# A change to a kernel

A Trainium2 kernel in raw Bass. Each change is traced through the code before it is run; then its result is given, and at the end why.

## The inputs

From the reference program:

~~~python
kernel_name = 'mk_prb_d1_jaxref_r8_52eec8'
~~~

The reference program's inputs, by name, type and shape:

~~~text
L0_attn_x: float32 [8, 1024, 128]
L0_attn_W_qkv: float32 [128, 384]
L0_attn_W_o: float32 [128, 128]
L0_ffn_centroids: float32 [8, 128]
L0_ffn_ln_g: float32 [8, 128]
L0_ffn_ln_b: float32 [8, 128]
L0_ffn_w1: float32 [8, 512, 128]
L0_ffn_b1: float32 [8, 512]
L0_ffn_w2: float32 [8, 128, 512]
L0_ffn_b2: float32 [8, 128]
~~~

## The kernel

This version passes the check below. Parts that the changes do not touch are left out, as marked.

~~~python
import concourse.bass as bass
from concourse import mybir
from contextlib import ExitStack
F32, BF16 = mybir.dt.float32, mybir.dt.bfloat16
I32, U32 = mybir.dt.int32, mybir.dt.uint32
ALU = mybir.AluOpType
ACT = mybir.ActivationFunctionType
AX = mybir.AxisListType.X
def reach(eng, sem, value):
    if value > 0:
        eng.wait_ge(sem, value)
def moe_attention_kernel(nc, x, w_qkv, w_o, centroids, ln_g, ln_b, w1, b1, w2, b2, out):
    B, L, D = x.shape
    E, F, _ = w1.shape
    P = 128
    H = 16
    DK = D // H
    NCH = L // P
    NT = B * NCH
    NTOK = B * L
    HALF = B // 2
    NQ = NT // HALF
    G = 4
    J = H // G
    FC = F // P
    NS = NT + E - 1
    ROW = D + 4
    RING = 8
    ROUNDS = (NS + RING - 1) // RING
    DEEP = 16
    EPS = 1e-5
    BATCH = G * HALF
# ... lines 33 to 42 left out
    STEPS = [(0, 0, B // 2), (0, B // 2, B)] + [(c, 0, B) for c in range(1, NCH)]
    RAW = 3
    x_v = x.rearrange("b (c p) d -> p c b d", p=P)
# ... lines 46 to 50 left out
    with ctx:
        def sb(name, shape, dt=F32):
            return ctx.enter_context(nc.sbuf_tensor(name, shape, dt))
        def sem(name):
            return ctx.enter_context(nc.semaphore(name))
        S = {}
        def s(name):
            if name not in S:
                S[name] = sem(name)
            return S[name]
        def bcast(v, axis, n):
            shape = list(v.shape)
# ... lines 63 to 69 stand in the diff
        wts = xT[:, :, :].rearrange("p t k -> p (t k)")
        wqkv = sb("wqkv", [P, 3 * D])
# ... lines 72 to 74 left out
        headmask = sb("headmask", [P, P])
        gmask = sb("gmask", [P, J * DK])
        eps = sb("eps", [P, 1])
        junk = sb("junk", [P, 1])
        small = sb("small", [E * FC + 3 * E, D])
        NSM = E * FC + 3 * E
        smallT = sb("smallT", [P, 2 * 32])
        b1T = sb("b1T", [P, E * FC])
        cenT = smallT[:, E * FC:E * FC + 32]
        gT = smallT[:, E * FC + E:E * FC + 2 * E]
        b2b = sb("b2b", [P, E, D])
        lbb = sb("lbb", [P, E, D])
        stats = sb("stats", [P, 2, B, 6])
        mv = sb("mv", [P, NT, 2])
# ... lines 89 to 94 stand in the diff
        kn = sb("kn", [P, 2, HALF * D])
        sq = sb("sq", [P, HALF * D])
        kvar = sb("kvar", [P, HALF * H])
        kstd = sb("kstd", [P, HALF * H])
        krs = sb("krs", [P, HALF * H])
        vp = sb("vp", [P, HALF * D])
        vz = sb("vz", [P, 2, NC, HALF, G, PAIRS, J * DK])
# ... lines 102 to 104 left out
        SW = J * DK
        GW = 64
        state = sb("state", [P, B, GW])
        smid = sb("smid", [P, HALF, GW])
        dstate = sb("dstate", [P, NC, HALF, GW])
        smask = sb("smask", [P, GW])
        res = sb("res", [P, 2, HALF, D])
# ... lines 112 to 130 left out
        before = sb("before", [P, E, E])
# ... lines 132 to 135 left out
        fold = sb("fold", [P, FC])
        id_i = sb("id_i", [P, NT], I32)
        tmp_nt = sb("tmp_nt", [P, NT])
        tmp_nt2 = sb("tmp_nt2", [P, NT])
        top = sb("top", [P, NT])
        pos_i = sb("pos_i", [P, NT], I32)
        eid_i = sb("eid_i", [P, NS + RING], I32)
        place = sb("place", [P, NS + 1])
# ... lines 144 to 149 stand in the diff
        room = qx[:, :, :, :, :].rearrange("p a i j t -> p (a i j t)")
        ht = room[:, 0:2 * F].rearrange("p (a f) -> p a f", a=2)
        ye = room[:, 2 * F:2 * F + DEEP * D].rearrange("p (k d) -> p k d", d=D)
        yb = room[:, 2 * F + DEEP * D:2 * F + DEEP * D + 2 * D].rearrange("p (a d) -> p a d", a=2)
        BANK = 512
        sc = ctx.enter_context(nc.psum_tensor("sc", [P, G * BANK], F32))
        SC = [sc[:, g * BANK:(g + 1) * BANK] for g in range(G)]
        banks = [ctx.enter_context(nc.psum_tensor(f"bank{i}", [P, BANK], F32)) for i in range(4)]
        FA, FB, Y = banks[0], banks[1], banks[2:4]
        RANK = HALF * GW
        def own_columns(up, par, c):
            v = vz[CH * up:CH * (up + 1), par, c, 0, 0, 0, 2 * DK * up:2 * DK * up + DK]
            return bass.AP(tensor=vz, offset=v.offset,
                           ap=[[2 * NC * HALF * G * PAIRS * SW, CH], [PAIRS * SW, HALF * G], [SW + DK, PAIRS], [1, DK]])
        def values_of(up, c):
            return vp[CH * c:CH * (c + 1), :].rearrange("p (q j d) -> p q j d", j=J, d=DK)[:, :, 2 * up:2 * up + 2, :]
        def by_act(h):
            return 1 if h < ROUTED else 0
        def inner(k):
            return SC[2 + k % 2] if k else FA
# ... lines 170 to 175 left out
            eng.load(regs, eid_i[0:1, RING * i:RING * i + RING + 4])
            return [eng.snap(r, min_val=0, max_val=E - 1) for r in regs]
# ... lines 178 to 196 stand in the diff
                reach(sp, s("b1_fold"), e - RAW + 1)
                sp.dma_start(w1raw[:, e % RAW, :, :], w1.rearrange("e (c p) d -> p e c d", p=P)[:, e, :, :])\
                  .then_inc(s(f"w_in{e % RAW}"), 16)
                sp.dma_start(w2raw[:, e % RAW, :], w2.rearrange("e d f -> d e f")[:, e, :])\
                  .then_inc(s(f"w_in{e % RAW}"), 16)
            def fill_tails():
                sp.wait_ge(s("zero_ready"), 2)
                sp.dma_start(slots_d[E * RT * P:(E * RT + 1) * P, :], empty[:, :]).then_inc(s("tails"), 16)
                sp.wait_ge(s("tail_ready"), 1)
                regs = [sp.alloc_register(f"tail{e}") for e in range(E)]
                sp.load(regs, tail_i[0:1, 0:E])
# ... lines 208 to 224 stand in the diff
                sp.wait_ge(s("res_ready"), n + 1)
                sp.dma_start(out_v[:, c, half * HALF:(half + 1) * HALF, :], res[:, half, :, :])\
                  .then_inc(s(f"attn_out{half}"), 16)
            for n in range(NQ - 1):
                if n + 3 < NCH:
# ... lines 230 to 236 stand in the diff
                    sp.dma_start(b2b[:, :, :], b2.partition_broadcast(P)).then_inc(s("b2_in"), 16)
                if 3 <= n < 3 + RAW:
# ... lines 239 to 243 left out
            tiles = [sp.alloc_register(f"tile{j}") for j in range(RING)]
            def load_slots(i):
                last = min(RING, NS - RING * i)
                sp.load(tiles[0:last], place_i[0:1, RING * i:RING * i + last])
                for j in range(last):
# ... lines 249 to 252 left out
                    sp.dma_start(xs[:, a, :], slots_v[:, bass.ds(tile, 1), :]).then_inc(s(f"se_in{a}"), 16)
            sp.wait_ge(s("eid_ready"), 1)
            sp.wait_ge(s("tails"), 16 * (E + 1))
            for a in range(2):
                sp.wait_ge(s(f"scattered{a}"), 16 * NT // 2)
# ... lines 258 to 262 left out
            for a in range(DEEP):
                sp.wait_ge(s(f"out_done{a}"), 16 * ((NS - a + DEEP - 1) // DEEP))
        @block.gpsimd
        def _(pool):
            pool.memset(ident[:, :], 0.0).then_inc(s("pool_c"), 1)
            pool.memset(causal[:, :], 1.0).then_inc(s("pool_c"), 1)
            pool.memset(headmask[:, :], 1.0).then_inc(s("pool_c"), 1)
# ... lines 270 to 276 left out
            hm = headmask[:, :].rearrange("p (h d) -> p h d", d=DK)
            pool.affine_select(out=hm, in_=hm, compare_op=ALU.is_ge, fill=0.0, base=0,
                               pattern=[[-DK, H], [0, DK]], channel_multiplier=1).then_inc(s("pool_m"), 1)
# ... lines 280 to 282 left out
            pool.affine_select(out=hm, in_=hm, compare_op=ALU.is_ge, fill=0.0, base=DK - 1,
                               pattern=[[DK, H], [0, DK]], channel_multiplier=-1).then_inc(s("pool_m"), 1)
# ... lines 285 to 287 left out
            pool.iota(id_i[:, :].rearrange("p (c b) -> p c b", b=B), [[P, NCH], [L, B]], base=0,
                      channel_multiplier=1).then_inc(s("pool_m"), 1)
            pool.iota(tail0_i[:, :], [[RT * P, E]], base=0, channel_multiplier=0).then_inc(s("pool_m"), 1)
# ... lines 291 to 309 stand in the diff
                if n == 0:
                    pool.wait_ge(s("vz_zero0"), NC)
# ... lines 312 to 317 left out
            def mask_scores(h):
                pool.wait_ge(s("se_sb"), h + 1)
                pv = pr[:, h % 2, 0, :].rearrange("p (j t) -> p j t", t=CH)
                pool.tensor_tensor(pv, pv, bcast(causal[:, :], 1, PAIR * TW // CH), ALU.mult).then_inc(s("pr_even"), 1)
            def send_rows(count):
                for t in range(sent[0], min(NT, sent[0] + count)):
                    if t % BATCH == 0:
                        pool.wait_ge(s("route_done"), t // BATCH + 1)
                        pool.wait_ge(s("rows_done"), t // BATCH + 1)
                    pool.indirect_dma_start(slots_d, bass.IndirectOffsetOnAxis(ap=pos_i[:, t:t + 1], axis=0),
                                            rows[:, t, :], None)\
                        .then_inc(s(f"scattered{t % 2}"), 16)
                    sent[0] = t + 1
            def state_middle(n):
                half = n % 2
# ... lines 333 to 336 left out
                else:
                    pool.tensor_tensor(smid[:, :, :], state[:, half * HALF:(half + 1) * HALF, :], dstate[:, 0, :, :],
                                       ALU.add).then_inc(s("smid_ready"), 1)
            def state_end(n):
                half = n % 2
# ... lines 342 to 344 left out
                pool.tensor_tensor(state[:, half * HALF:(half + 1) * HALF, :], smid[:, :, :], dstate[:, 1, :, :],
                                   ALU.add).then_inc(s("state_ready"), 1)
# ... lines 347 to 371 stand in the diff
                send_rows(1)
                if h % 2 == 0:
                    pool.wait_ge(s("av_ps"), h)
                    send_rows(1)
                    if n + 1 < NQ:
                        pool.wait_ge(s("q_ps"), n + 2)
                        send_rows(1)
                elif n + 1 < NQ:
# ... lines 380 to 387 stand in the diff
                pool.wait_ge(s(f"attn_out{half}"), 16 * NCH)
            def scatter_out(k):
                a = k % DEEP
                pool.wait_ge(s("ye_ready"), k + 1)
                pool.indirect_dma_start(out_rows,
                                        bass.IndirectOffsetOnAxis(ap=xs[:, a, D + 2:D + 3].bitcast(U32), axis=0),
                                        ye[:, a, :], None, bounds_check=NTOK - 1, oob_is_err=False,
                                        compute_op=ALU.add).then_inc(s(f"out_done{a}"), 16)
# ... lines 396 to 398 left out
        def _(act):
            def ln_root(st):
                c, lo, hi = STEPS[st]
                act.wait_ge(s("mv_ready"), st + 1)
                if c >= 2:
# ... lines 404 to 417 stand in the diff
                                     bank[:, :].rearrange("p (i t) -> p i t", t=P), ACT.Copy).then_inc(s("xT_sb"), 1)
            def affT_copy(b):
                act.wait_ge(s("affT_ps"), b + 1)
                reach(act, s("aff_ps"), b)
                nc.scalar.activation(affT[:, :], Y[0][:, :], ACT.Copy).then_inc(s("affT_sb"), 1)
            def q_expand(n, j):
                if j == 0:
                    act.wait_ge(s("q_ps"), n + 1)
                    reach(act, s("sc_ps"), 2 * (n - 1))
                ins = nc.scalar.activation(qx[:, n % 2, :, j, :], FA[:, :].rearrange("p (i t) -> p i t", t=P), ACT.Copy,
                                           scale=gmask[:, j * DK:j * DK + 1])
# ... lines 429 to 433 left out
            def k_square(n):
                act.wait_ge(s("kn_sb"), n + 1)
                reach(act, s("kvar_ready"), n)
                nc.scalar.activation(sq[:, :], kn[:, n % 2, :], ACT.Square).then_inc(s("sq_ready"), 1)
# ... lines 438 to 444 stand in the diff
                tiles = slice(b * BATCH, (b + 1) * BATCH)
                nc.scalar.activation(tmp_nt2[:, tiles], tmp_nt[:, tiles], ACT.Sqrt, bias=eps[:, 0:1])\
                    .then_inc(s("std2_ready"), 1)
            def score_copy(h):
                act.wait_ge(s("sc_ps"), h + 1)
                reach(act, s("av_ps"), h - 1)
                nc.scalar.activation(pr[:, h % 2, 0, :], SC[0], ACT.Copy).then_inc(s("se_sb"), 1)
# ... lines 452 to 463 left out
            def small_copy():
                act.wait_ge(s("small_ps"), 1)
                nc.scalar.activation(smallT[:, 0:NSM], Y[1][:, 0:NSM], ACT.Copy).then_inc(s("small_sb"), 1)
# ... lines 467 to 470 left out
            def kn_copy(n):
                act.wait_ge(s("kn_ps"), n + 1)
                reach(act, s("ds_ps"), n - 1)
                nc.scalar.activation(kn[:, n % 2, :], FB[:, :], ACT.Copy).then_inc(s("kn_sb"), 1)
            def y_copy(n):
                act.wait_ge(s("av_ps"), 2 * n + 2)
                reach(act, s("out_ps"), n - 1)
                nc.scalar.activation(y[:, n % 2, :], Y[n % 2][:, :], ACT.Copy).then_inc(s("y_sb"), 1)
            def w1_copy(e):
                act.wait_ge(s("w1_ps"), e + 1)
                nc.scalar.activation(wts[:, WE * e:WE * e + F], FA[:, :], ACT.Copy, scale=gT[:, e:e + 1])\
                    .then_inc(s("w1_sb"), 1)
            def w2_copy(e):
                act.wait_ge(s("w2_ps"), e + 1)
                act.wait_ge(s("v_ps"), 2 * e + 2)
# ... lines 486 to 501 stand in the diff
            values_across(0)
            for h in range(NH):
                n = h // 2
                more = n + 1 < NQ
                norm = n + 1 < NCH
# ... lines 507 to 511 left out
                if h % 2 == 0:
                    if more:
                        kT_copy(n + 1)
                    if norm:
                        ln_root(n + 2)
                    if n:
                        y_copy(n - 1)
# ... lines 519 to 526 stand in the diff
                    if more:
                        k_root(n + 1)
# ... lines 529 to 536 left out
                    if norm:
                        xT_copy(2 * n + 2, FA)
                        xT_copy(2 * n + 3, FB)
                    elif n - 7 < E:
                        w1_copy(n - 7)
# ... lines 542 to 547 stand in the diff
                act.wait_ge(s("sex_ps"), k + 1)
                reach(act, s("h_ps"), k - 1)
                nc.scalar.activation(xsT[:, k % 2, :], SC[k % 2][:, 0:P], ACT.Copy).then_inc(s("sex_sb"), 1)
# ... lines 551 to 554 left out
            def se_relu(k, e):
                act.wait_ge(s("h_ps"), k + 1)
                reach(act, s("d_ps"), k - 1)
                for c in range(FC):
                    last = nc.scalar.activation(ht[:, k % 2, c * P:(c + 1) * P], inner(k)[:, c * P:(c + 1) * P],
                                                ACT.Relu, bias=b1T[:, bass.ds(e * FC + c, 1)])
# ... lines 561 to 590 left out
        def _(dve):
            chain = [0]
            def link(ins):
                chain[0] += 1
                ins.then_inc(s("dve_chain"), 1)
                dve.wait_ge(s("dve_chain"), chain[0])
            nc.vector.memset(eps[:, :], EPS).then_inc(s("eps_ready"), 1)
# ... lines 598 to 602 left out
            for e in range(E):
                nc.vector.memset(desc[:, e:e + 1], float(E - e))
                nc.vector.memset(before[:, e, e:E], 0.0)
# ... lines 606 to 619 stand in the diff
                c, lo, hi = STEPS[st]
                dve.wait_ge(s("stats_done"), st + 1)
                for b in range(lo, hi):
                    last = nc.vector.bn_aggr(mv[:, c * B + b, :], stats[:, c % 2, b, :])
                last.then_inc(s("mv_ready"), 1)
            def ln_inverse(st):
                c, lo, hi = STEPS[st]
                dve.wait_ge(s("std_ready"), st + 1)
                nc.vector.reciprocal(rstd[:, c * B + lo:c * B + hi], std[:, c % 2, lo:hi]).then_inc(s("rstd_ready"), 1)
                dve.wait_ge(s("rstd_ready"), st + 1)
            def ln_shift(st):
# ... lines 631 to 664 stand in the diff
                nc.vector.tensor_copy(kT[:, n % 2, :], FB[:, :]).then_inc(s("kT_sb"), 1)
            def kn_copy(n):
                dve.wait_ge(s("kn_ps"), n + 1)
                reach(dve, s("ds_ps"), n - 1)
# ... lines 669 to 679 stand in the diff
                reach(dve, s("ds_ps"), n)
                reach(dve, s("vz_own"), n)
                reach(dve, s("vz_across"), n)
                nc.vector.tensor_tensor(vp[:, :].rearrange("p (q d) -> p q d", d=DK),
                                        bank[:, :].rearrange("p (q d) -> p q d", d=DK), bcast(krs[:, :], 2, DK),
                                        ALU.mult).then_inc(s("v_sb"), 1)
            def score_mask(h):
                dve.wait_ge(s("sc_ps"), h + 1)
                reach(dve, s("av_ps"), h - 1)
                a = by_act(h)
                for b in range(PAIR if h == NH - 1 else 1):
                    w = slice(b * TW, (b + 1) * TW) if h == NH - 1 else slice(0, PAIR * TW)
                    j = (w.stop - w.start) // CH
                    nc.vector.tensor_tensor(pr[:, h % 2, a:G, w].rearrange("p g (j t) -> p g j t", t=CH),
                                            sc[:, a * BANK:G * BANK].rearrange("p (g w) -> p g w", w=BANK)[:, :, w]
                                            .rearrange("p g (j t) -> p g j t", t=CH),
                                            bcast(bcast(causal[:, :], 1, j), 1, G - a), ALU.mult).then_inc(s("so_sb"), 1)
            def dstate_first(n):
                dve.wait_ge(s("ds_ps"), n + 1)
                reach(dve, s("smid_ready"), n)
                nc.vector.tensor_tensor(dstate[:, 0, :, :], Y[n % 2][:, 0:HALF * GW].rearrange("p (i k) -> p i k", k=GW),
                                        bcast(smask[:, :], 1, HALF), ALU.mult).then_inc(s("dsta_sb"), 1)
            def dstate_second(n):
                reach(dve, s("state_ready"), n)
                nc.vector.tensor_tensor(dstate[:, 1, :, :], FA[:, 0:HALF * GW].rearrange("p (i k) -> p i k", k=GW),
                                        bcast(smask[:, :], 1, HALF), ALU.mult).then_inc(s("dstb_sb"), 1)
            def state_steps(n):
                st = state[:, (n % 2) * HALF:(n % 2 + 1) * HALF, :]
                dve.wait_ge(s("dsta_sb"), n + 1)
                reach(dve, s("inter_ps"), n)
                nc.vector.tensor_tensor(smid[:, :, :], st, dstate[:, 0, :, :], ALU.add).then_inc(s("smid_ready"), 1)
                if n < NQ - 2:
                    dve.wait_ge(s("smid_ready"), n + 1)
                    dve.wait_ge(s("dstb_sb"), n + 1)
                    reach(dve, s("intera_ps"), n - 1)
                    nc.vector.tensor_tensor(st, smid[:, :, :], dstate[:, 1, :, :], ALU.add).then_inc(s("state_ready"), 1)
# ... lines 716 to 724 stand in the diff
                for c in range(FC):
                    last = nc.vector.scalar_tensor_tensor(out=w1raw[:, e % RAW, c, :], in0=w1raw[:, e % RAW, c, :], scalar=1.0,
                                                          in1=lbb[:, e, :], op0=ALU.mult, op1=ALU.mult,
                                                          accum_out=fold[:, c:c + 1])
                link(last)
                nc.vector.tensor_tensor(b1T[:, e * FC:(e + 1) * FC], smallT[:, e * FC:(e + 1) * FC], fold[:, :],
                                        ALU.add).then_inc(s("b1_fold"), 1)
            def over_e(v):
                return bcast(v, 2, E)
            def over_t(v, n=NT):
                return bcast(v, 1, n)
            def aff_copy(b):
                dve.wait_ge(s("aff_ps"), b + 1)
                nc.vector.tensor_copy(aff[:, b * BATCH:(b + 1) * BATCH, :].rearrange("p (g i) e -> p i g e", g=G),
                                      Y[0][:, :].rearrange("p (i g r) -> p i g r", i=HALF, g=G)[:, :, :, 0:E])\
                    .then_inc(s("aff_sb"), 1)
            def choose(b):
                tiles = slice(b * BATCH, (b + 1) * BATCH)
# ... lines 743 to 748 stand in the diff
            def count(b):
                first = b * BATCH
                cur = ohb[:, first:first + BATCH, :]
                step = 1
                while step < BATCH:
# ... lines 754 to 756 left out
                    ins = nc.vector.tensor_tensor(nxt[:, step:BATCH, :], cur[:, step:BATCH, :],
                                                  cur[:, 0:BATCH - step, :], ALU.add)
                    if last_step and b == 0:
                        ins.then_inc(s("counted"), 1)
                    else:
                        link(ins)
                    cur = nxt
                    step *= 2
                if b:
                    dve.wait_ge(s("counted"), b)
                    nc.vector.tensor_tensor(cur, cur, over_t(total[:, first - 1, :], BATCH), ALU.add)\
                        .then_inc(s("counted"), 1)
            def second_norm(b):
                tiles = slice(b * BATCH, (b + 1) * BATCH)
                link(nc.vector.tensor_tensor(tmp_nt[:, tiles], rstd[:, tiles], rstd[:, tiles], ALU.mult))
                nc.vector.tensor_tensor(tmp_nt[:, tiles], tmp_nt[:, tiles], mv[:, tiles, 1], ALU.mult)\
                    .then_inc(s("var2_ready"), 1)
# ... lines 774 to 780 stand in the diff
                    link(nc.vector.tensor_scalar(cnt_i[:, :], FA[:, RANK + BATCH * E:RANK + BATCH * E + E], float(P - 1), None, ALU.add))
                nc.vector.tensor_tensor(rank[:, :, :], FA[:, RANK:RANK + BATCH * E].rearrange("p (t e) -> p t e", e=E),
                                        ohb[:, b * BATCH:(b + 1) * BATCH, :], ALU.mult).then_inc(s("rank_sb"), 1)
            def places(b):
                tiles = slice(b * BATCH, (b + 1) * BATCH)
                dve.wait_ge(s("rank_sb"), b + 1)
                link(nc.vector.tensor_reduce(out=top[:, tiles], in_=rank[:, :, :], axis=AX, op=ALU.add))
                nc.vector.tensor_copy(pos_i[:, tiles], top[:, tiles]).then_inc(s("route_done"), 1)
            def tiles_of_experts():
                nc.vector.scalar_tensor_tensor(out=tail_i[:, :], in0=cnt_i[:, :], scalar=float(1 - P), in1=tail0_i[:, :],
                                               op0=ALU.add, op1=ALU.add).then_inc(s("tail_ready"), 1)
                dve.wait_ge(s("tail_ready"), 1)
                link(nc.vector.tensor_scalar(cnt_i[:, :], cnt_i[:, :], 7, None, ALU.arith_shift_right))
                link(nc.vector.tensor_copy(cnt[:, 0, :], cnt_i[:, :]))
# ... lines 795 to 797 left out
            def slots_begun():
                link(nc.vector.tensor_scalar(cnt[:, 0, :], cnt[:, 0, :], -1.0, float(RT), ALU.mult, ALU.add))
                link(nc.vector.tensor_tensor(eidf, over_t(cnt[:, 1, :], NS), bcast(iotk[:, :], 2, E), ALU.is_le))
            def experts_of_slots():
                link(nc.vector.tensor_reduce(out=place[:, 0:NS], in_=eidf, axis=AX, op=ALU.add))
                link(nc.vector.tensor_scalar(eid_i[:, 2:NS + 2], place[:, 0:NS], float(E - 1), None, ALU.min))
            def places_of_slots():
                link(nc.vector.tensor_tensor(eidf, eidf, over_t(cnt[:, 0, :], NS), ALU.mult))
            def slots_placed():
                link(nc.vector.tensor_reduce(out=place[:, 0:NS], in_=eidf, axis=AX, op=ALU.add))
                link(nc.vector.tensor_tensor(place[:, 0:NS], place[:, 0:NS], iotk[:, :], ALU.add))
                nc.vector.tensor_scalar(place_i[:, 0:NS], place[:, 0:NS], float(E * RT), None, ALU.min)\
                    .then_inc(s("eid_ready"), 1)
            def se_scale(k):
# ... lines 812 to 819 stand in the diff
            def se_shift(k, e):
# ... lines 821 to 828 stand in the diff
                dve.wait_ge(s("yb_ready"), k + 1)
                dve.wait_ge(s("d_ps"), k + 1)
                nc.vector.scalar_tensor_tensor(out=ye[:, a, :], in0=banks[k % 2][:, 0:D],
# ... lines 832 to 847 stand in the diff
                norm = n + 1 < NCH
                stat = n + 2 < NCH
                if h % 2 == 0:
# ... lines 851 to 861 left out
                    if n >= LATE:
                        state_steps(n)
# ... lines 864 to 870 stand in the diff
                        second_norm(n // 2 - 1)
                        choose(n // 2 - 1)
# ... lines 873 to 921 left out
            dve.wait_ge(s("sc_ps"), NH)
# ... lines 923 to 937 left out
        def _(pe):
            mm = nc.tensor.matmul
            pe.wait_ge(s("ident_ready"), 1)
# ... lines 941 to 956 stand in the diff
            def affinities(b):
                n = 2 * b + 1
                pe.wait_ge(s("res_ready"), n)
                pe.wait_ge(s("xT_sb"), HALF * (b + 1))
                pe.wait_ge(s("small_sb"), 2)
                for g in range(G):
                    u = G * b + g
                    last = mm(Y[0][32 * g:32 * (g + 1), :], cenT, xT[:, HALF * u:HALF * (u + 1), :]
                              .rearrange("p i t -> p (i t)"), start=True, stop=True)
                last.then_inc(s("affT_ps"), 1)
            def affinities_back(b):
                pe.wait_ge(s("affT_sb"), b + 1)
                for i in range(HALF):
                    last = nc.tensor.transpose(Y[0][:, i * P:(i + 1) * P], affT[:, i * P:(i + 1) * P], ident[:, :])
                last.then_inc(s("aff_ps"), 1)
            def first_left(n):
                pe.wait_ge(s("xT_sb") if n + 1 < NCH else s("w1_sb"), 2 * n + 3 if n + 1 < NCH else n - 6)
            def second_left(n):
                pe.wait_ge(s("xT_sb") if n + 1 < NCH else s("w2_sb"), 2 * n + 4 if n + 1 < NCH else n - 6)
            def q_project(n):
# ... lines 977 to 980 left out
                mm(FA[:, :], wqkv[:, 0:D], xT[:, HALF * n:HALF * (n + 1), :].rearrange("p i t -> p (i t)"), start=True,
                   stop=True).then_inc(s("q_ps"), 1)
# ... lines 983 to 1006 left out
            def w2_transpose(e):
                for c in range(FC):
                    last = nc.tensor.transpose(FB[:, c * P:(c + 1) * P], w2raw[:, e % RAW, c * P:(c + 1) * P], ident[:, :])
                last.then_inc(s("w2_ps"), 1)
# ... lines 1011 to 1030 left out
            def scores(h):
# ... lines 1032 to 1048 left out
                last.then_inc(s("sc_ps"), 1)
# ... lines 1050 to 1053 left out
            def inter_first(n):
                half = n % 2
# ... lines 1056 to 1065 left out
            def inter_second(n):
                half = n % 2
# ... lines 1068 to 1075 left out
            def products(h):
                n = h // 2
                half = n % 2
# ... lines 1079 to 1097 left out
            def output(n):
                pe.wait_ge(s("y_sb"), n + 1)
                for i in range(HALF):
                    last = mm(Y[n % 2][:, i * D:(i + 1) * D], y[:, n % 2, i * P:(i + 1) * P], wo[:, :], start=True, stop=True)
                last.then_inc(s("out_ps"), 1)
            def rank_tokens(b):
                tiles = slice(b * BATCH, (b + 1) * BATCH)
                pe.wait_ge(s("counted"), b + 1)
                to = FA[:, RANK:RANK + BATCH * E]
                mm(to, notbefore[:, :], ohb[:, tiles, :].rearrange("p t e -> p (t e)"), start=True, stop=False)
                mm(to, onesb[:, :], total[:, tiles, :].rearrange("p t e -> p (t e)"), start=False, stop=False)
                last = mm(to.rearrange("p (t e) -> p t e", e=E), onesb[:, :], bcast(base[:, :], 1, BATCH), start=False,
                          stop=True)
# ... lines 1111 to 1125 stand in the diff
                n = h // 2
                more = n + 1 < NQ
                norm = n + 1 < NCH
# ... lines 1129 to 1167 left out
            def se_trans(k):
                pe.wait_ge(s("xss_ready"), k + 1)
                reach(pe, s("sex_sb"), k - 1)
                to = SC[k % 2][:, 0:P] if k > 1 else FB[:, k * P:(k + 1) * P]
                nc.tensor.transpose(to, xss[:, k % 2, :], ident[:, :]).then_inc(s("sex_ps"), 1)
# ... lines 1173 to 1222 left out
~~~

## The check

Each version is built for the chip and then run in the instruction-level simulator with its race detector on. The run must end, and the outputs must be finite and agree with the reference within bounds. A version can fail by a data race, a semaphore race, a deadlock, NaN or inf, wrong values, a read of memory that it has not written, or a refusal by the build. The simulator fills memory that was never written with NaN and refuses most reads of bytes that still belong to an earlier tile.

## Change 1, to the kernel above

~~~diff
--- before.py
+++ after.py
@@ -63,7 +63,6 @@
             return v.unsqueeze(axis).to_broadcast(shape[:axis] + [n] + shape[axis:])
         WE = F + FC * D
         tokens = sb("tokens", [P, 3 * WE])
-        xin = tokens[:, 0:2 * B * D].rearrange("p (a b d) -> p a b d", a=2, b=B)
         ws = tokens[:, :].rearrange("p (a w) -> p a w", a=3)
         rows = sb("rows", [P, NT, ROW])
         xT = sb("xT", [P, NT, P])
@@ -89,6 +88,10 @@
         std = sb("std", [P, 2, B])
         rstd = sb("rstd", [P, NT])
         nmr = sb("nmr", [P, NT])
+        onep = sb("onep", [P, NT])
+        kadd = sb("kadd", [P, NT])
+        avg = sb("avg", [P, P])
+        cmean = sb("cmean", [P, 1])
         qx = sb("qx", [P, 2, HALF, J, P])
         qT = sb("qT", [P, 2, HALF * P])
         kT = sb("kT", [P, 2, HALF * P])
@@ -144,6 +147,10 @@
         place_i = sb("place_i", [P, NS + 1], I32)
         xs = rows[:, 0:DEEP, :]
         empty = sb("empty", [P, ROW])
+        def raw_rows(c, lo, hi):
+            return rows[:, c * B + lo:c * B + hi, 0:D]
+        def first_tile(n):
+            return (n // 2) * B + (n % 2) * HALF
         xss = wide[:, 0:2 * D].rearrange("p (a d) -> p a d", a=2)
         xsT = wide[:, 2 * D:4 * D].rearrange("p (a d) -> p a d", a=2)
         assert NS * E >= 4 * D
@@ -178,19 +185,7 @@
         @block.sync
         def _(sp):
             def load_tokens(c):
-                if c == 2:
-                    sp.wait_ge(s("lnx_act"), 2)
-                if c > 2:
-                    sp.wait_ge(s("lnx_act"), c)
-                    sp.wait_ge(s("lnx_pool"), 2 * (c - 2))
-                if c >= 2:
-                    sp.wait_ge(s("lnx_dve"), c)
-                sp.dma_start(xin[:, c % 2, :, :], x_v[:, c, :, :]).then_inc(s(f"x_in{c + 1}"), 16)
-            def load_resid(n):
-                half = n % 2
-                reach(sp, s(f"attn_out{half}"), 16 * (n // 2))
-                sp.dma_start(res[:, half, :, :], x_v[:, n // 2, half * HALF:(half + 1) * HALF, :])\
-                  .then_inc(s(f"resid_in{half}"), 16)
+                sp.dma_start(raw_rows(c, 0, B), x_v[:, c, :, :]).then_inc(s(f"x_in{c + 1}"), 16)
             def load_expert(e):
                 reach(sp, s("w1_ps"), e - RAW + 1)
                 reach(sp, s("w2_ps"), e - RAW + 1)
@@ -208,17 +203,15 @@
                 for e in range(E):
                     row = sp.snap(regs[e], min_val=0, max_val=((E - 1) * RT + RT - 1) * P)
                     sp.dma_start(slots_d[bass.ds(row, P), :], empty[:, :]).then_inc(s("tails"), 16)
+            sp.dma_start(wqkv[:, :], w_qkv).then_inc(s("wqkv_in"), 16)
             for st, (c, lo, hi) in enumerate(STEPS[:2]):
-                sp.dma_start(xin[:, c, lo:hi, :], x_v[:, c, lo:hi, :]).then_inc(s(f"x_in{st}"), 16)
-            sp.dma_start(wqkv[:, :], w_qkv).then_inc(s("wqkv_in"), 16)
+                sp.dma_start(raw_rows(c, lo, hi), x_v[:, c, lo:hi, :]).then_inc(s(f"x_in{st}"), 16)
             sp.dma_start(small[0:E * FC, :], b1.rearrange("e (c p) -> (e c) p", p=P)).then_inc(s("small_in"), 16)
             sp.dma_start(small[E * FC:E * FC + E, :], centroids).then_inc(s("small_in"), 16)
             sp.dma_start(small[E * FC + E:E * FC + 2 * E, :], ln_g).then_inc(s("small_in"), 16)
             sp.dma_start(small[E * FC + 2 * E:NSM, :], ln_b).then_inc(s("small_in"), 16)
             load_tokens(1)
             sp.dma_start(wo[:, :], w_o).then_inc(s("wo_in"), 16)
-            load_resid(0)
-            load_resid(1)
             load_tokens(2)
             def store_quad(n):
                 c, half = n // 2, n % 2
@@ -230,7 +223,6 @@
                     load_tokens(n + 3)
                 if n:
                     store_quad(n - 1)
-                    load_resid(n + 1)
                 if n == 2:
                     sp.dma_start(lbb[:, :, :], ln_b.partition_broadcast(P)).then_inc(s("lb_in"), 16)
                 if n == 4:
@@ -291,19 +283,11 @@
             pool.wait_ge(s("zero_ready"), 1)
             pool.memset(empty[:, D + 2:D + 3].bitcast(I32), NTOK).then_inc(s("zero_ready"), 1)
             pool.wait_ge(s("pool_m"), 8)
-            pool.wait_ge(s("lnx_dve"), 2)
+            pool.wait_ge(s("rstd_ready"), 2)
             for c in range(NC):
                 pool.memset(vz[:, 1, c, :, :, :, :], 0.0).then_inc(s("vz_zero1"), 1)
             pool.wait_ge(s("vz_zero1"), NC)
             sent = [0]
-            def ln_norm(st, tiles):
-                c = STEPS[st][0]
-                pool.wait_ge(s("rstd_ready"), st + 1)
-                for b in tiles:
-                    t = c * B + b
-                    last = pool.tensor_scalar(rows[:, t, 0:D], xin[:, c % 2, b, :], mv[:, t, 0:1], rstd[:, t:t + 1],
-                                              ALU.subtract, ALU.mult)
-                last.then_inc(s("lnx_pool"), 1)
             def values_own(n):
                 pool.wait_ge(s("v_sb"), n + 1)
                 reach(pool, s("av_ps"), 2 * (n - 1))
@@ -347,25 +331,20 @@
             values_own(0)
             for h in range(ROUTED):
                 n = h // 2
+                if h % 2 and n > 3:
+                    pool.wait_ge(s("sc_ps"), h + 1)
+                    send_rows(1)
                 mask_scores(h)
                 if h % 2 == 0:
                     state_middle(n)
                     state_end(n)
                     if n > 3:
-                        send_rows(1)
-                    if n + 1 < NCH:
-                        ln_norm(n + 2, range(4))
-                        ln_norm(n + 2, (4,))
-                    else:
-                        pool.wait_ge(s("q_ps"), n + 2)
-                        send_rows(1)
+                        send_rows(1 if n + 1 < NCH else 2)
                 else:
-                    if n + 1 >= NCH:
-                        send_rows(1)
                     if n + 1 < LATE:
                         values_own(n + 1)
                     if n >= 3:
-                        send_rows(2)
+                        send_rows(3 if n == 3 else 2)
             for h in range(ROUTED, NH):
                 n = h // 2
                 pool.wait_ge(s("sc_ps"), h + 1)
@@ -380,8 +359,6 @@
                     pool.wait_ge(s("v_ps"), n + 2)
                     send_rows(1)
                     pool.wait_ge(s("out_ps"), n)
-                    send_rows(1)
-                    pool.wait_ge(s("w2_ps"), n - 6)
                     send_rows(1)
             assert sent[0] == NT
             for half in range(2):
@@ -404,14 +381,15 @@
                     act.wait_ge(s("rstd_ready"), c)
                 nc.scalar.activation(std[:, c % 2, lo:hi], mv[:, c * B + lo:c * B + hi, 1], ACT.Sqrt, bias=eps[:, 0:1])\
                     .then_inc(s("std_ready"), 1)
-            def ln_norm(st, tiles):
-                c = STEPS[st][0]
-                act.wait_ge(s("nmr_ready"), st + 1)
-                for b in tiles:
-                    t = c * B + b
-                    last = nc.scalar.activation(rows[:, t, 0:D], xin[:, c % 2, b, :], ACT.Identity, bias=nmr[:, t:t + 1],
-                                                scale=rstd[:, t:t + 1])
-                last.then_inc(s("lnx_act"), 1)
+            def residual(n):
+                half = n % 2
+                act.wait_ge(s("nmr_ready"), 1 + n if n < 2 else n // 2 + 2)
+                reach(act, s(f"attn_out{half}"), 16 * (n // 2))
+                for i in range(HALF):
+                    t = first_tile(n) + i
+                    last = nc.scalar.activation(res[:, half, i, :], rows[:, t, 0:D], ACT.Identity, bias=nmr[:, t:t + 1],
+                                                scale=onep[:, t:t + 1])
+                last.then_inc(s("resid_ready"), 1)
             def xT_copy(u, bank):
                 act.wait_ge(s("xT_ps"), u + 1)
                 nc.scalar.activation(xT[:, HALF * u:HALF * (u + 1), :],
@@ -438,7 +416,7 @@
             def k_root(n):
                 act.wait_ge(s("kvar_ready"), n + 1)
                 reach(act, s("krs_ready"), n)
-                nc.scalar.activation(kstd[:, :], kvar[:, :], ACT.Sqrt, scale=1.0 / DK, bias=eps[:, 0:1])\
+                nc.scalar.activation(kstd[:, :], kvar[:, :], ACT.Sqrt, scale=1.0 / DK)\
                     .then_inc(s("kstd_ready"), 1)
             def second_root(b):
                 act.wait_ge(s("var2_ready"), b + 1)
@@ -486,16 +464,14 @@
                 nc.scalar.activation(wts[:, WE * e + F:WE * (e + 1)], FB[:, :], ACT.Copy).then_inc(s("w2_sb"), 1)
             act.wait_ge(s("eps_ready"), 1)
             nc.scalar.activation(junk[:, :], eps[:, :], ACT.Sqrt)
+            xT_copy(0, SC[0])
             ln_root(0)
-            ln_norm(0, (0, 1))
-            ln_root(1)
-            xT_copy(0, SC[0])
-            ln_norm(1, (4, 5))
             act.wait_ge(s("masks_ready"), 1)
             for j in range(J):
                 q_expand(0, j)
             k_square(0)
             xT_copy(1, Y[0])
+            ln_root(1)
             k_root(0)
             score_copy(0)
             q_copy(0)
@@ -519,8 +495,6 @@
                     if more:
                         kn_copy(n + 1)
                         k_square(n + 1)
-                    if norm:
-                        ln_norm(n + 2, (5, 6))
                     if n in (2, 4, 6, 8):
                         second_root(n // 2 - 1)
                 else:
@@ -542,6 +516,7 @@
                         w2_copy(n - 7)
                     if more and n + 1 >= LATE:
                         values_own(n + 1)
+                    residual(n)
                     if n == 0:
                         small_copy()
             def se_xT(k):
@@ -606,14 +581,14 @@
                 if e:
                     nc.vector.memset(before[:, e, 0:e], 1.0)
             nc.vector.memset(smallT[:, NSM:2 * 32], 0.0).then_inc(s("small_sb"), 1)
-            nc.vector.memset(rows[:, :, D + 3], 0.0)
+            nc.vector.memset(avg[:, :], 1.0 / D).then_inc(s("avg_ready"), 1)
             for c in range(NC):
                 nc.vector.memset(vz[:, 0, c, :, :, :, :], 0.0).then_inc(s("vz_zero0"), 1)
             def ln_stats(st, tiles):
                 c, lo, hi = STEPS[st]
                 dve.wait_ge(s(f"x_in{st}"), 16)
                 for b in tiles:
-                    last = nc.vector.bn_stats(stats[:, c % 2, b, :], xin[:, c % 2, b, :])
+                    last = nc.vector.bn_stats(stats[:, c % 2, b, :], rows[:, c * B + b, 0:D])
                 if tiles[-1] == hi - 1:
                     last.then_inc(s("stats_done"), 1)
             def ln_moments(st):
@@ -631,34 +606,32 @@
                 c, lo, hi = STEPS[st]
                 nc.vector.scalar_tensor_tensor(out=nmr[:, c * B + lo:c * B + hi], in0=mv[:, c * B + lo:c * B + hi, 0],
                                                scalar=-1.0, in1=rstd[:, c * B + lo:c * B + hi], op0=ALU.mult,
-                                               op1=ALU.mult).then_inc(s("nmr_ready"), 1)
-            def ln_norm(st, tiles):
-                c = STEPS[st][0]
-                for b in tiles:
-                    t = c * B + b
-                    last = nc.vector.tensor_scalar(rows[:, t, 0:D], xin[:, c % 2, b, :], mv[:, t, 0:1], rstd[:, t:t + 1],
-                                                   ALU.subtract, ALU.mult)
-                last.then_inc(s("lnx_dve"), 1)
-            ln_stats(0, range(*STEPS[0][1:]))
-            ln_moments(0)
+                                               op1=ALU.mult)
+                nc.vector.tensor_scalar(kadd[:, c * B + lo:c * B + hi], mv[:, c * B + lo:c * B + hi, 1], EPS, EPS * DK,
+                                        ALU.add, ALU.mult)
+                nc.vector.tensor_scalar(onep[:, c * B + lo:c * B + hi], rstd[:, c * B + lo:c * B + hi], 1.0, None,
+                                        ALU.add).then_inc(s("nmr_ready"), 1)
+            def wqkv_centre(a, name):
+                dve.wait_ge(s("wmean_ps"), a + 1)
+                cols = slice(a * D, (a + 1) * D)
+                nc.vector.tensor_tensor(wqkv[:, cols], wqkv[:, cols], SC[1][:, cols], ALU.subtract).then_inc(s(name), 1)
             dve.wait_ge(s("pool_m"), 8)
             nc.vector.tensor_reduce(out=gmask[:, :], in_=headmask[:, :].rearrange("p (g k) -> p k g", g=G), axis=AX,
                                     op=ALU.add).then_inc(s("masks_ready"), 1)
-            ln_inverse(0)
-            ln_shift(0)
-            ln_norm(0, (2, 3))
-            ln_stats(1, range(*STEPS[1][1:]))
-            ln_moments(1)
-            dve.wait_ge(s("wqkv_in"), 16)
+            nc.vector.tensor_reduce(out=smask[:, :], in_=headmask[:, :].rearrange("p (g k) -> p k g", k=GW), axis=AX,
+                                    op=ALU.add)
+            wqkv_centre(0, "wq_ready")
+            wqkv_centre(1, "wk_ready")
+            dve.wait_ge(s("wk_ready"), 1)
             wk = wqkv[:, D:2 * D].rearrange("p (h d) -> p h d", d=DK)
             link(nc.vector.tensor_reduce(out=tmp_nt[:, 0:H], in_=wk, axis=AX, op=ALU.add))
             link(nc.vector.tensor_scalar(tmp_nt[:, 0:H], tmp_nt[:, 0:H], 1.0 / DK, None, ALU.mult))
-            nc.vector.tensor_tensor(wk, wk, bcast(tmp_nt[:, 0:H], 2, DK), ALU.subtract).then_inc(s("wqkv_ready"), 1)
-            ln_inverse(1)
-            ln_shift(1)
-            ln_norm(1, (6, 7))
-            nc.vector.tensor_reduce(out=smask[:, :], in_=headmask[:, :].rearrange("p (g k) -> p k g", k=GW), axis=AX,
-                                    op=ALU.add)
+            nc.vector.tensor_tensor(wk, wk, bcast(tmp_nt[:, 0:H], 2, DK), ALU.subtract).then_inc(s("wk_ready"), 1)
+            wqkv_centre(2, "wv_ready")
+            ln_stats(0, range(*STEPS[0][1:]))
+            ln_moments(0)
+            ln_inverse(0)
+            ln_shift(0)
             def kT_copy(n):
                 dve.wait_ge(s("kT_ps"), n + 1)
                 reach(dve, s("sc_ps"), 2 * (n - 1))
@@ -669,11 +642,18 @@
                 nc.vector.tensor_copy(kn[:, n % 2, :], FB[:, :]).then_inc(s("kn_sb"), 1)
             def k_var(n):
                 dve.wait_ge(s("sq_ready"), n + 1)
-                nc.vector.tensor_reduce(out=kvar[:, :], in_=sq[:, :].rearrange("p (h d) -> p h d", d=DK), axis=AX,
-                                        op=ALU.add).then_inc(s("kvar_ready"), 1)
+                t = first_tile(n)
+                kv = kvar[:, :].rearrange("p (i h) -> p i h", h=H)
+                dve.wait_ge(s("nmr_ready"), 1 + n if n < 2 else n // 2 + 2)
+                link(nc.vector.tensor_reduce(out=kvar[:, :], in_=sq[:, :].rearrange("p (h d) -> p h d", d=DK), axis=AX,
+                                             op=ALU.add))
+                nc.vector.tensor_tensor(kv, kv, bcast(kadd[:, t:t + HALF], 2, H), ALU.add).then_inc(s("kvar_ready"), 1)
             def k_rstd(n):
                 dve.wait_ge(s("kstd_ready"), n + 1)
-                nc.vector.reciprocal(krs[:, :], kstd[:, :]).then_inc(s("krs_ready"), 1)
+                t = first_tile(n)
+                kr = krs[:, :].rearrange("p (i h) -> p i h", h=H)
+                link(nc.vector.reciprocal(krs[:, :], kstd[:, :]))
+                nc.vector.tensor_tensor(kr, kr, bcast(rstd[:, t:t + HALF], 2, H), ALU.mult).then_inc(s("krs_ready"), 1)
             def v_scale(n, bank):
                 dve.wait_ge(s("v_ps"), n + 1)
                 dve.wait_ge(s("krs_ready"), n + 1)
@@ -716,9 +696,13 @@
             def result(n):
                 half = n % 2
                 dve.wait_ge(s("out_ps"), n + 1)
-                dve.wait_ge(s(f"resid_in{half}"), 16 * (n // 2 + 1))
-                nc.vector.tensor_tensor(res[:, half, :, :], Y[n % 2][:, :].rearrange("p (i d) -> p i d", d=D),
-                                        res[:, half, :, :], ALU.add).then_inc(s("res_ready"), 1)
+                dve.wait_ge(s("resid_ready"), n + 1)
+                for i in range(HALF):
+                    t = first_tile(n) + i
+                    last = nc.vector.scalar_tensor_tensor(out=res[:, half, i, :], in0=Y[n % 2][:, i * D:(i + 1) * D],
+                                                          scalar=rstd[:, t:t + 1], in1=res[:, half, i, :], op0=ALU.mult,
+                                                          op1=ALU.add)
+                last.then_inc(s("res_ready"), 1)
             def b1_fold(e):
                 dve.wait_ge(s("w1_ps"), e + 1)
                 dve.wait_ge(s("lb_in"), 16)
@@ -743,6 +727,7 @@
                 dve.wait_ge(s("aff_sb"), b + 1)
                 link(nc.vector.tensor_reduce(out=rows[:, tiles, D + 1], in_=aff[:, tiles, :], axis=AX, op=ALU.max))
                 link(nc.vector.tensor_tensor(rt1[:, :, :], aff[:, tiles, :], over_e(rows[:, tiles, D + 1]), ALU.is_ge))
+                nc.vector.tensor_tensor(rows[:, tiles, D + 1], rows[:, tiles, D + 1], rstd[:, tiles], ALU.mult)
                 link(nc.vector.tensor_tensor(rt1[:, :, :], rt1[:, :, :], over_t(desc[:, :], BATCH), ALU.mult))
                 link(nc.vector.tensor_reduce(out=top[:, tiles], in_=rt1[:, :, :], axis=AX, op=ALU.max))
                 link(nc.vector.tensor_tensor(ohb[:, tiles, :], rt1[:, :, :], over_e(top[:, tiles]), ALU.is_equal))
@@ -774,7 +759,10 @@
             def second_rstd(b):
                 tiles = slice(b * BATCH, (b + 1) * BATCH)
                 dve.wait_ge(s("std2_ready"), b + 1)
-                nc.vector.reciprocal(rows[:, tiles, D], tmp_nt2[:, tiles]).then_inc(s("rows_done"), 1)
+                link(nc.vector.reciprocal(tmp_nt[:, tiles], tmp_nt2[:, tiles]))
+                link(nc.vector.tensor_tensor(rows[:, tiles, D], rstd[:, tiles], tmp_nt[:, tiles], ALU.mult))
+                nc.vector.scalar_tensor_tensor(out=rows[:, tiles, D + 3], in0=mv[:, tiles, 0], scalar=-1.0,
+                                               in1=rows[:, tiles, D], op0=ALU.mult, op1=ALU.mult).then_inc(s("rows_done"), 1)
             def ranks(b):
                 dve.wait_ge(s("rank_ps"), b + 1)
                 if b == NB - 1:
@@ -812,8 +800,8 @@
                 a = k % DEEP
                 dve.wait_ge(s(f"se_in{a}"), 16 * (k // DEEP + 1))
                 reach(dve, s("sex_ps"), k - 1)
-                nc.vector.tensor_scalar(xss[:, k % 2, :], xs[:, a, 0:D], xs[:, a, D:D + 1], None, ALU.mult)\
-                    .then_inc(s("xss_ready"), 1)
+                nc.vector.tensor_scalar(xss[:, k % 2, :], xs[:, a, 0:D], xs[:, a, D:D + 1], xs[:, a, D + 3:D + 4], ALU.mult,
+                                        ALU.add).then_inc(s("xss_ready"), 1)
             def se_weights(k, e):
                 reach(dve, s("d_ps"), k - 2)
                 nc.vector.tensor_copy(ws[:, k % 3, :], wts[:, bass.ds(e * WE, WE)]).then_inc(s("ws_ready"), 1)
@@ -821,8 +809,8 @@
                 a = k % DEEP
                 reach(dve, s("ye_ready"), k - 1)
                 dve.wait_ge(s("gates"), k // RING + 1)
-                nc.vector.scalar_tensor_tensor(out=yb[:, k % 2, :], in0=b2b[:, e, :], scalar=xs[:, a, D + 1:D + 2],
-                                               in1=xs[:, a, 0:D], op0=ALU.mult, op1=ALU.add).then_inc(s("yb_ready"), 1)
+                nc.vector.tensor_scalar(yb[:, k % 2, :], b2b[:, e, :], xs[:, a, D + 1:D + 2], None, ALU.mult)\
+                    .then_inc(s("yb_ready"), 1)
             def se_result(k):
                 a = k % DEEP
                 reach(dve, s(f"out_done{a}"), 16 * (k // DEEP))
@@ -832,16 +820,26 @@
                                                scalar=xs[:, a, D + 1:D + 2], in1=yb[:, k % 2, :], op0=ALU.mult,
                                                op1=ALU.add).then_inc(s("ye_ready"), 1)
             kT_copy(0)
+            ln_stats(1, range(*STEPS[1][1:]))
+            kn_copy(0)
+            ln_moments(1)
+            k_var(0)
+            ln_inverse(1)
+            ln_shift(1)
             ln_stats(2, range(4))
-            kn_copy(0)
-            ln_stats(2, range(4, B))
-            k_var(0)
-            ln_moments(2)
             k_rstd(0)
             v_scale(0, Y[1])
             nc.vector.tensor_scalar(notbefore[:, :], ones_v[:, :], 1.0, None, ALU.subtract)
             nc.vector.tensor_copy(iotk[:, :], iot_i[:, :])
             nc.vector.tensor_copy(rows[:, :, D + 2].bitcast(I32), id_i[:, :])
+            ln_stats(2, range(4, B))
+            ln_moments(2)
+            cen = small[E * FC:E * FC + E, :]
+            mean = cmean[E * FC:E * FC + E, :]
+            dve.wait_ge(s("small_in"), 64)
+            link(nc.vector.tensor_reduce(out=mean, in_=cen, axis=AX, op=ALU.add))
+            link(nc.vector.tensor_scalar(mean, mean, 1.0 / D, None, ALU.mult))
+            nc.vector.tensor_scalar(cen, cen, mean, None, ALU.subtract).then_inc(s("cen_ready"), 1)
             for h in range(NH):
                 n = h // 2
                 more = n + 1 < NQ
@@ -864,7 +862,6 @@
                     if norm:
                         ln_inverse(n + 2)
                         ln_shift(n + 2)
-                        ln_norm(n + 2, (7,))
                     if stat:
                         ln_stats(n + 3, range(4))
                     if n in (2, 4, 6):
@@ -941,16 +938,19 @@
             def keep_busy(count):
                 for _ in range(count):
                     nc.tensor.transpose(SC[3][:, 0:P], ident[:, :], ident[:, :])
-            keep_busy(22)
+            def weight_means():
+                pe.wait_ge(s("avg_ready"), 1)
+                pe.wait_ge(s("wqkv_in"), 16)
+                for a in range(3):
+                    cols = slice(a * D, (a + 1) * D)
+                    mm(SC[1][:, cols], avg[:, :], wqkv[:, cols], start=True, stop=True).then_inc(s("wmean_ps"), 1)
+            keep_busy(18)
             def small_transpose():
                 pe.wait_ge(s("small_in"), 64)
+                pe.wait_ge(s("cen_ready"), 1)
                 nc.tensor.transpose(Y[1][:, 0:NSM], small[:, :], ident[0:NSM, 0:NSM]).then_inc(s("small_ps"), 1)
             def x_transpose(u, bank):
-                pe.wait_ge(s("lnx_act") if u < 2 else s("lnx_pool"), u + 1 if u < 2 else u - 1)
-                if u >= 2 and u % 2:
-                    pe.wait_ge(s("lnx_act"), u // 2 + 2)
-                if u < 2 or u % 2:
-                    pe.wait_ge(s("lnx_dve"), u + 1 if u < 2 else u // 2 + 2)
+                pe.wait_ge(s(f"x_in{u if u < 2 else u // 2 + 1}"), 16)
                 for i in range(HALF):
                     last = nc.tensor.transpose(bank[:, i * P:(i + 1) * P], rows[:, HALF * u + i, 0:D], ident[:, :])
                 last.then_inc(s("xT_ps"), 1)
@@ -1111,15 +1111,17 @@
                 if b == NB - 1:
                     last = mm(FA[:, RANK + BATCH * E:RANK + BATCH * E + E], onesb[:, :], total[:, NT - 1, :], start=True, stop=True)
                 last.then_inc(s("rank_ps"), 1)
+            weight_means()
             x_transpose(0, SC[0])
-            keep_busy(9)
-            pe.wait_ge(s("wqkv_in"), 16)
+            keep_busy(4)
+            pe.wait_ge(s("wq_ready"), 1)
             pe.wait_ge(s("xT_sb"), 1)
             q_project(0)
-            pe.wait_ge(s("wqkv_ready"), 1)
+            pe.wait_ge(s("wk_ready"), 2)
             kT_project(0)
             x_transpose(1, Y[0])
             k_transpose(0)
+            pe.wait_ge(s("wv_ready"), 1)
             v_project(0, Y[1])
             pe.wait_ge(s("wo_in"), 16)
             for h in range(NH):
~~~

### Trace

Step 1. Hunks in order.
- `xin` goes; `onep`, `kadd`, `avg`, `cmean` and helpers `raw_rows`, `first_tile` come.
- SP loads raw x into `rows[:, t, 0:D]` without waits; `load_resid` goes; `w_qkv` loads first.
- Pool loses `ln_norm`; its vz memset waits `rstd_ready`; `send_rows` counts move; one wait on `w2_ps` goes.
- ACT gains `residual` (semaphore `resid_ready`), loses `ln_norm`; `k_root` loses its bias; the prologue is reordered.
- DVE: `avg` memset, `ln_shift` writes three vectors, `wqkv_centre` reads SC[1]; `k_var`, `k_rstd`, `result`, `choose`, `second_rstd`, `se_scale`, `se_shift` change; centroids are centred.
- PE: `weight_means` into SC[1], new waits in `x_transpose` and the prologue.

Step 2. Is the algebra kept? With x raw and each weight column minus its mean over D, W'x = W(x-m), so only rstd is missing. K: the wanted scale is rstd/sqrt(rstd²S/DK+EPS) = 1/sqrt(S/DK + EPS(var+EPS)). `kadd` is (var+EPS)·EPS·DK, added to S, and `scale=1.0 / DK` follows: equal. V's rstd enters by `kr * rstd`; q's rstd enters in `result` as `scalar=rstd[:, t:t + 1]`, where the row of Y is the token. The scores are linear (a causal mask multiply only), so the factors commute.

Step 3. Residual: `onep` and `nmr` give x(1+rstd) - m·rstd = x + LN(x). Formerly res held x and `yb` added LN(x) by scatter; `se_shift` now gives b2·gate only. The sum is unchanged for a token with one slot. The second norm: column D = rstd·rs2, column D+3 = -m·that; `se_scale` does mult then add, giving LN(x)·rs2. Two fp32 pointer scalars share a dtype, as the Trainium skill's page on scalar operands demands.

Step 4. Gate: centred centroids give x·(c-mean c) = (x-m)·c; the argmax compare in `rt1` uses raw values on both sides and is linked before `rows[.., D+1]` is multiplied by `rstd`. A positive factor leaves the choice alone. Later readers are DMAs behind `route_done`, which the same engine increments after.

Step 5. Which partitions hold `cen`? `w1_copy` moves a whole 512-column bank as F, so FC=4; the 32-wide `cenT` and the w2 counts fit E=8, giving start partition 32, a quadrant start. `cmean` uses the same partitions. `small_in` 64 covers all four loads; both intermediate ops are linked; `small_transpose` waits `cen_ready`.

Step 6. Prologue for a cycle. DVE sets `avg_ready`, then waits `wmean_ps`. PE: `weight_means` needs `avg_ready` and `wqkv_in`; then `x_transpose(0)` needs `x_in0`. ACT: `xT_copy(0)`, then `ln_root(0)` on `mv_ready` 1, which DVE reaches after `wqkv_centre(2)`. DVE's `ln_inverse(0)` waits `std_ready` 1: met. PE: `q_project(0)` on `wq_ready`, `kT_project(0)` on `wk_ready` 2, `x_transpose(1)`, `k_transpose(0)`. ACT: q_expand, `k_square(0)` on `kn_sb` (DVE `kn_copy(0)`), `xT_copy(1)`, `ln_root(1)` on `mv_ready` 2 (DVE, after kn_copy), `k_root(0)`. DVE: `k_var(0)` on `sq_ready`, `ln_inverse(1)` on `std_ready` 2, `k_rstd(0)`. No ring.

Step 7. Same-engine reads. `ln_shift` increments only on the third op, and Vector's queue is in order; `k_var` waits `nmr_ready`. The index: n=0→1, n=1→2, n=2,3→3, n=15→9; STEPS has NCH+1=9 entries, and step n+2 is produced in pass n, ahead of `k_var(n+1)`. `k_rstd` links the reciprocal before the multiply. `second_rstd` links both its first ops. `wk_ready` 1 is waited for before wk is reduced.

Step 8. Who guards `res`? `residual(n)` waits `attn_out{half}` for 16·(n//2): n=2 needs 16, made by `store_quad(0)`; n=15 needs 112, seven stores of that half. `result(n)` waits `resid_ready` n+1, and residual(n) precedes `y_copy(n)` on ACT, so `out_ps` cannot be waited for in a ring. Left-out lines 239 to 243 of SP are not judged.

Step 9. `rows` columns: D, D+1, D+2, D+3 are all written before `rows_done`/`route_done`, so dropping the D+3 memset leaves no hole. The x load orders through `x_in`, `stats_done`, `mv_ready`. `xs` overwrites rows 0 to 15 after the scatters; ACT's reads of them are ordered by `resid_ready`, `res_ready` and SP's own wait.

Step 10. `x_transpose` lost waits on ACT and DVE that may also have freed FA and FB. Is the bank still guarded? `w2_transpose(e)` takes FB in the same slot of later passes and contains no wait, so a guard would have to be in its caller; the left-out lines 1129 to 1167 decide it. Nothing printed shows a lost guard.

Step 11. Does `assert sent[0] == NT` hold? NT=64. With r routed quads: n=3 sends 3, n=4 to 6 four each, later routed ones 5, the tail loop 6 per n below 15, then 3. The sum is 15+5(r-7)+6(15-r)+3 = 73-r, so r≤9 is enough. Before it was 84-2r, good to r=10. ROUTED is left out. The odd `3 if n == 3` is what brings r=9 to exactly 64, which suggests 9; r=10 would stop the build.

Step 12. SC[1]: `wqkv_centre(0)` waits `wmean_ps` 1 and reads columns 0 to 127, while PE may write columns 128 to 255 of that bank. Bytes are disjoint, but the Trainium skill's PSUM page says a TensorE write and a VectorE read in one bank and quadrant collide. This is unordered on the printed lines. In the passing code `se_trans(1)` writes FB columns 128 on, with `reach(pe, s("sex_sb"), 0)` empty, while tile 0's copy may read FB columns 0 to 127; so a byte-disjoint overlap of this kind seems to pass the check's detector. The hazard stays on silicon and as the chief doubt here. Reuse of SC[1] by `scores(0)` is ordered by `wv_ready`. `weight_means` reads raw wqkv slices before DVE rewrites each one.

Step 13. Weighing: values, waits and lifetimes agree. The doubts are the SC[1] bank overlap (would be B) and the send count (would be H). The riskiest new access is DVE's read of SC[1], closed bytewise by `dve.wait_ge(s("wmean_ps"), a + 1)`. The forecast is that the version passes.

Verdict before the run: it passes the check (chance of passing: 73 in 100).

### Result

The version failed with a data race.

~~~text
PsumBankConflict: PSUM bank conflict (core 0): DVE READ(sc) and the earlier PE WRITE(sc) both use PSUM bank 1, partitions 0-31, and nothing orders them: the earlier instruction is PE instruction #21 and engine DVE is only synchronized with PE instructions through #19.
Prior Instruction I-7860 :  PE Matmult out=[dt.float32@sc_set+768:[[2048, 128], [1, 128]]] in=[dt.float32@wqkv_set+256:[[384, 128], [1, 128]], dt.float32@avg_set:[[128, 128], [1, 128]]] start_tensor_calc=True stop_tensor_calc=True tile_size=(128, 128) tile_position=(0, 0)  update:S[wmean_ps]++1
Current Instruction I-4888 : DVE TensorTensor wait:S[wmean_ps]>=1 out=[dt.float32@wqkv_set:[[384, 128], [1, 128]]] in=[dt.float32@wqkv_set:[[384, 128], [1, 128]], dt.float32@sc_set+512:[[2048, 128], [1, 128]]] op=AluOpType.subtract  update:S[wq_ready]++1
~~~

## Trying a fix

Step 12 found this overlap. The message's DVE read at `sc_set+512` is `wqkv_centre(0)`, synchronized only through PE #19; PE #21, at `sc_set+768` and `wqkv_set+256`, is the third matmul of `weight_means`. The repair can finish every bank 1 write before the first read.

~~~diff
--- before.py
+++ after.py
@@ -613,5 +613,5 @@
                                         ALU.add).then_inc(s("nmr_ready"), 1)
             def wqkv_centre(a, name):
-                dve.wait_ge(s("wmean_ps"), a + 1)
+                dve.wait_ge(s("wmean_ps"), 3)
                 cols = slice(a * D, (a + 1) * D)
                 nc.vector.tensor_tensor(wqkv[:, cols], wqkv[:, cols], SC[1][:, cols], ALU.subtract).then_inc(s(name), 1)
~~~

Three increments come from the three matmuls, so the first read now follows all of them. PE needs only `ident_ready`, `avg_ready` and `wqkv_in` to reach 3, so no ring forms, and `scores(0)` reuses SC[1] after `wv_ready`. No count or space changes. The remaining risk is a fault hidden behind this early one, above all the FA and FB guards that `x_transpose` lost, whose callers are left out, or a numeric bound. Chance of passing: 72 in 100.

The patched version passed the check.

The run confirms that with `dve.wait_ge(s("wmean_ps"), 3)` no unordered access to the bank is left, and that nothing hidden made the check fail; the patched version was not run on a chip. The patch cures the fault. The first subtract can no longer overlap the second and third matmul, nor the second subtract the third matmul, which is the overlap that the rule forbids. The rest of the change is kept. The forecast's concern over FA and FB rested on left-out callers, and the run reported no fault there.

## Why change 1 failed

The deciding rule is on the Trainium skill's PSUM page: guard by bank × quadrant, not by address, since a TensorE write against a VectorE read there collides even at disjoint columns.

Before the change `weight_means` and `wqkv_centre` did not exist. DVE took the means of wk from `wqkv` in SBUF, after `wqkv_in`, and no matmul wrote a mean into PSUM.

On a chip that page reports PSUM_COLLISION and mostly wrong data for the reader if the two overlap in time. Whether these short instructions overlap there was not run.

The trace in hindsight. Step 12 found the unordered overlap, quoted the page that calls it a collision, and then talked itself out of it. It inferred from `se_trans(1)` in FB that the checker tolerates byte-disjoint sharing of a bank. That rested on `reach(pe, s("sex_sb"), k - 1)` being empty at k=1, without showing that nothing else orders the two accesses: `pe.wait_ge(s("xss_ready"), k + 1)` is one further wait, and the path behind it was not traced. The copy that would read FB is not printed either: the printed one in `se_xT` reads `SC[k % 2][:, 0:P]`. The passing kernel cannot show a tolerance that way. The printed facts sufficed: three increments, a wait for the first, one bank, two engines.

Step 13 then set this aside as a doubt and forecast a pass, although step 12 had already found the accesses unordered. Its statement that the waits agree was false: `dve.wait_ge(s("wmean_ps"), a + 1)` covers the bytes read, but not the later writes to the bank.

Step 11's send count did not stop this build, since the simulator ran. The remaining steps' claims about values and ordering are supported by the patched version's pass only in the simulator, and no run tested them one by one.

To carry over. When several matmuls fill column ranges of one PSUM bank and another engine starts on the first range after the first increment, check the order by bank and quadrant. Each later matmul into the bank and quadrants being read must be ordered against the read: the reader's wait covers that matmul, or the matmul waits until the read is done. Otherwise the ranges belong in different banks.
